# A change to a kernel

A Trainium2 kernel in raw Bass. Each change is traced through the code before it is run; then its result is given, and at the end why.

## The inputs

From the reference program:

~~~python
kernel_name = 'mk_conv_attn_hybrid_d2_conv_nchw256_r4_a270c8'
~~~

The reference program's inputs, by name, type and shape:

~~~text
x: float32 [4, 64, 16, 16]
L0_conv_ln2d_w: float32 [64]
L0_conv_ln2d_b: float32 [64]
L0_conv_inproj_w: float32 [64, 64]
L0_conv_inproj_b: float32 [64]
L0_conv_dw2d_w: float32 [64, 3, 3]
L0_conv_dw2d_b: float32 [64]
L0_conv_ssm_ln_w: float32 [64]
L0_conv_ssm_ln_b: float32 [64]
L0_conv_ssm_in_w: float32 [256, 64]
L0_conv_ssm_in_b: float32 [256]
L0_conv_ssm_dw_w: float32 [128, 3]
L0_conv_ssm_dw_b: float32 [128]
L0_conv_ssm_out_w: float32 [64, 128]
L0_conv_ssm_out_b: float32 [64]
L0_conv_outproj_w: float32 [64, 64]
L0_conv_outproj_b: float32 [64]
L1_attn_W_qkv: float32 [192, 64]
L1_attn_b_qkv: float32 [192]
L1_attn_kln_w: float32 [16, 1, 4]
L1_attn_kln_b: float32 [16, 1, 4]
L1_attn_vln_w: float32 [16, 1, 4]
L1_attn_vln_b: float32 [16, 1, 4]
L1_attn_W_proj: float32 [64, 64]
L1_attn_b_proj: float32 [64]
L1_ffn_Wg: float32 [64, 8]
L1_ffn_bg: float32 [8]
L1_ffn_W1: float32 [8, 64, 256]
L1_ffn_b1: float32 [8, 256]
L1_ffn_W2: float32 [8, 256, 64]
L1_ffn_b2: float32 [8, 64]
~~~

## The kernel

This version passes the check below. Parts that the changes do not touch are left out, as marked.

~~~python
from contextlib import ExitStack
import concourse.bass as bass
from concourse import mybir
F32 = mybir.dt.float32
F32R = mybir.dt.float32r
BF16 = mybir.dt.bfloat16
I32 = mybir.dt.int32
ALU = mybir.AluOpType
ACT = mybir.ActivationFunctionType
AX = mybir.AxisListType
LN_EPS_CONV = 1e-6
LN_EPS_TOKEN = 1e-5
STD_EPS_HEAD = 1e-5
TINY_VARIANCE = 1e-19
# ... lines 15 to 23 left out
def conv_attention_moe(nc: bass.Bass, a: dict, shapes: dict, out: bass.AP):
    B, C, H, W = shapes["x"]
    L = H * W
    P = 128
    PAIRS = B // 2
    T = L // P
    HID = shapes["L0_conv_ssm_in_w"][0] // 2
    HEADS, _, HC = shapes["L1_attn_kln_w"]
    E, _, FH = shapes["L1_ffn_W1"]
    CK = FH // P
# ... lines 34 to 36 left out
    PH = L + 2 * W
    assert 2 * C == P and HID == P and H == W and T == 2 and PAIRS == 2 and 2 * L == 512
    with ExitStack() as ctx:
        def sb(name, shape, dt=F32):
            return ctx.enter_context(nc.sbuf_tensor(name, shape, dt))
# ... lines 42 to 44 left out
            return ctx.enter_context(nc.semaphore(name))
        psT = ps("psT", [P, PAIRS, 512])
# ... lines 47 to 53 stand in the diff
        late = sb("late", [P, DW])
        x_sb = sb("x_sb", [P, PAIRS, L])
        w1_nat = sb("w1_nat", [P, E, FH])
        w2_sb = sb("w2_sb", [P, E * CK, C])
        in_raw = early[:, 0:P]
        vec = early[:, P:P + NVEC]
        sout_raw = ssm_in[:, 4, :]
# ... lines 61 to 71 left out
        warm = sb("warm", [P, 512], BF16)
        ident = sb("ident", [P, P])
# ... lines 74 to 84 left out
        kln_bL = sb("kln_bL", [P, 1])
        out_b = sb("out_b", [P, 1])
# ... lines 87 to 93 stand in the diff
        sout_w = sb("sout_w", [P, 3, P])
        sout_b = sb("sout_b", [P, 1])
        outproj_q = sb("outproj_q", [P, C])
# ... lines 97 to 99 left out
        kv_b = sb("kv_b", [P, 2 * P])
        w1_hl = sb("w1_hl", [P, E, FH], F32R)
# ... lines 102 to 111 stand in the diff
        y_sb = sb("y_sb", [P, PAIRS, L])
        gate_s = sb("gate_s", [P, PAIRS, 2, L])
# ... lines 114 to 120 left out
        x1 = sb("x1", [P, PAIRS, L])
        xa_c = sb("xa_c", [P, PAIRS, L])
# ... lines 123 to 139 left out
        t2 = sb("t2", [P, PAIRS, L])
# ... lines 141 to 165 left out
        hs = sb("hs", [P, RING, 2 * L])
        prod = sb("prod", [P, 4, L])
# ... lines 168 to 184 stand in the diff
            return ap.rearrange("p (q l) -> p q l", q=2)
        def cols(i, n=1):
            return vec[:, i:i + n]
        def hidden_bank(c):
            return (psA, psB)[c % 2][:, c // 2 % 2, :]
        def copies_bank(h):
            return (psM, psT)[h][:, h, :]
        block = ctx.enter_context(nc.Block())
        out_pairs = out.rearrange("(h q) c y x -> h (q c) (y x)", q=2)
# ... lines 194 to 204 stand in the diff
                sp.dma_start(out_pairs[h], fin[:, h, :]).then_inc(S["out_done"], 16)
            sp.wait_ge(S["out_done"], 16 * PAIRS)
        @block.gpsimd
        def _(pool):
            def identity():
                nc.gpsimd.memset(ident[:, :], 0.0).then_inc(S["ident0"], 1)
                pool.wait_ge(S["ident0"], 1)
                nc.gpsimd.affine_select(out=ident[:, :], in_=ident[:, :], compare_op=ALU.not_equal, fill=1.0, base=0,
                                        pattern=[[-1, P]], channel_multiplier=1).then_inc(S["ident_ok"], 1)
            def zero_borders():
                nc.gpsimd.memset(zpad[:, :, :, :], 0.0).then_inc(S["zeros_ok"], 1)
                nc.gpsimd.memset(u_sb[:, :, :, 0:1], 0.0).then_inc(S["zeros_ok"], 1)
                nc.gpsimd.memset(u_sb[:, :, :, PH - 1:PH], 0.0).then_inc(S["zeros_ok"], 1)
            def ones_everywhere():
                nc.gpsimd.memset(ones[:, :], 1.0).then_inc(S["ones_ok"], 1)
            def ones_in_first_row():
                nc.gpsimd.memset(first_row[:, :], 0.0).then_inc(S["row0"], 1)
                pool.wait_ge(S["row0"], 1)
                nc.gpsimd.memset(first_row[0:1, :], 1.0).then_inc(S["row_ok"], 1)
                pool.wait_ge(S["row_ok"], 1)
            def ones_beside_values():
                nc.gpsimd.memset(kv_n[:, :, :, 2 * P:2 * P + 1], 1.0).then_inc(S["ones_ok"], 1)
            def small_constants():
                nc.gpsimd.memset(minus_half[:, :], -0.5).then_inc(S["half_ok"], 1)
                nc.gpsimd.iota(rev8[:, :], pattern=[[-1, E]], base=E, channel_multiplier=0,
                               allow_small_or_imprecise_dtypes=True).then_inc(S["rev_ok"], 1)
            def mask_of_heads():
                hm = head_mask[:, :].rearrange("p (g d) -> p g d", d=HC)
                nc.gpsimd.memset(head_mask[:, :], 1.0 / L).then_inc(S["mask0"], 1)
                pool.wait_ge(S["mask0"], 1)
# ... lines 235 to 241 left out
            def gate_pickers():
# ... lines 243 to 250 left out
                for q in range(2):
                    nc.gpsimd.tensor_copy(pick_q[:, :, q, :], spread[:, :, q:q + 1].to_broadcast([6 * E, E, C]))\
                        .then_inc(S["pickq_ok"], 1)
                pool.wait_ge(S["pickq_ok"], 2)
            def identity_in_bf16():
                pool.wait_ge(S["ident_ok"], 1)
                nc.gpsimd.tensor_copy(ident_bf[:, :], ident[:, :]).then_inc(S["bf_ok"], 1)
            def ssm_out_weights():
                pool.wait_ge(S["early_in"], 16)
                pool.wait_ge(S["ssm_in"], 16)
                for tap, (fwd, bwd) in enumerate(((0, 2), (1, 1), (2, 0))):
                    for d, k in enumerate((fwd, bwd)):
                        nc.gpsimd.tensor_scalar(sout_w[:, tap, d * C:(d + 1) * C], sout_raw[:, d * C:(d + 1) * C],
                                                cols(V_SSM_DW + k), None, ALU.mult).then_inc(S["sout_w_ok"], 1)
            def wrap_columns(h):
                pool.wait_ge(S["u_ok"], h + 1)
                pool.wait_ge(S["zeros_ok"], 3)
                nc.gpsimd.tensor_copy(u_sb[:, h, :, 1:W], u_sb[:, h, :, L:L + W - 1]).then_inc(S["u_left"], 1)
                nc.gpsimd.tensor_copy(u_sb[:, h, :, L + W:L + 2 * W - 1],
                                      u_sb[:, h, :, W + 1:2 * W]).then_inc(S["u_right"], 1)
                pool.wait_ge(S["u_right"], h + 1)
            def bad_dirs(h, k):
                pool.wait_ge(S["dirs_ok"], 2 * h + k + 1)
                nc.gpsimd.tensor_scalar(dirs_bad[:, h, k, :], dirs[:, h, k, :], 0.0, 0.0, ALU.mult, ALU.add)\
                    .then_inc(S["dbad_ok"], 1)
                pool.wait_ge(S["dbad_ok"], 2 * h + k + 1)
            def bad_out(h):
                pool.wait_ge(S["o_ok"], h + 1)
                nc.gpsimd.tensor_scalar(o_bad[:, h, :], o_sb[:, h, :], 0.0, 0.0, ALU.mult, ALU.add)\
                    .then_inc(S["obad_ok"], 1)
# ... lines 281 to 297 stand in the diff
                if i % (E // 2) == 0:
                    pool.wait_ge(S["t2_ok"], h + 1)
                    nc.gpsimd.tensor_tensor(acc[:, h, 0, :], t2[:, h, :], prod[:, 0, :], ALU.add).then_inc(S["acc_ok"], 1)
                    nc.gpsimd.tensor_copy(acc[:, h, 1, :], prod[:, 1, :]).then_inc(S["acc_ok"], 1)
                else:
                    pool.wait_ge(S["acc_ok"], 2 * i)
                    nc.gpsimd.tensor_tensor(acc[:, h, :, :], acc[:, h, :, :], prod[:, 2 * i % 4:2 * i % 4 + 2, :],
                                            ALU.add).then_inc(S["acc_ok"], 2)
# ... lines 306 to 333 left out
            accumulate(6)
        @block.scalar
# ... lines 336 to 349 stand in the diff
                nc.scalar.activation(conv_diag[:, i, :], ident[:, :], ACT.Copy, scale=cols(V_CONV + PE_TAPS[i]))\
                    .then_inc(S["diag_ok"], 1)
            def in_weights():
                act.wait_ge(S["early_in"], 16)
                nc.scalar.activation(in_w[:, :], in_raw, ACT.Copy, scale=cols(V_LN0_W)).then_inc(S["in_w_ok"], 1)
            def in_bias():
# ... lines 356 to 367 stand in the diff
                nc.scalar.activation(ssm_w[:, :, :, :].rearrange("p g q o -> p (g q) o"), ssm_in[:, 0:4, :], ACT.Copy,
                                     scale=cols(V_LN1_W)).then_inc(S["ssm_w_ok"], 1)
            def ssm_biases():
                act.wait_ge(S["ssmb_ps"], 2)
                nc.scalar.activation(ssm_b[:, 0:1], psB[:, 1, 0:1], ACT.Identity, bias=cols(V_SSM_A_B))\
                             .then_inc(S["ssm_b_ok"], 1)
                nc.scalar.activation(ssm_b[:, 1:2], psB[:, 1, 1:2], ACT.Identity, bias=cols(V_SSM_G_B))\
                             .then_inc(S["ssm_b_ok"], 1)
                nc.scalar.activation(sout_b0[:, :], psB[:, 1, 2:3], ACT.Identity, bias=cols(V_SSM_OUT_B))\
# ... lines 377 to 380 left out
            def ssm_gate(h):
                act.wait_ge(S["ag_ps"], 2 * h + 1)
                act.wait_ge(S["ssm_b_ok"], 2)
                nc.scalar.activation(gate_s[:, h, :, :], per_q(psB[:, h, :]), ACT.Sigmoid, bias=ssm_b[:, 1:2])\
                    .then_inc(S["sig_ok"], 1)
            def w1_high(i):
                act.wait_ge(S["w1_in"], 16)
                nc.scalar.copy(w1_hl[:, 2 * i:2 * i + 2, :], w1_nat[:, 2 * i:2 * i + 2, :]).then_inc(S["w1h_ok"], 1)
            def gate_high():
                act.wait_ge(S["late_in"], 16)
                nc.scalar.copy(gate_hl[:, :], gate_w).then_inc(S["gateh_ok"], 1)
            def ssm_out(h, k):
                bank = (psA, psB)[k][:, h, :]
                act.wait_ge(S["dirs_ps"], 2 * h + k + 1)
                act.wait_ge(S["sout_b_ok"], 1)
                nc.scalar.activation(dirs[:, h, k, :], bank, ACT.Identity, bias=sout_b[:, 0:1],
                                     scale=1.0 / CLAMP).then_inc(S["dirs_ok"], 1)
# ... lines 398 to 410 left out
            def head_rstd(h):
                act.wait_ge(S["ss_ok"], h + 1)
                nc.scalar.activation(ss_ln[:, h, :], ss[:, h, :], ACT.Ln, scale=1.0 / (HC - 1),
                                     bias=TINY_VARIANCE).then_inc(S["ssln_ok"], 1)
# ... lines 415 to 417 left out
                nc.scalar.activation(std_ln[:, h, :], std[:, h, :], ACT.Ln, bias=STD_EPS_HEAD).then_inc(S["stdln_ok"], 1)
                act.wait_ge(S["stdln_ok"], h + 1)
                nc.scalar.activation(rinv[:, h, :], std_ln[:, h, :], ACT.Exp, scale=-1.0).then_inc(S["rinv_ok"], 1)
            def attention_weight(h):
                act.wait_ge(S["zT_ps"], 2 * h + 2)
                nc.scalar.copy(zT[:, h, :], psT[:, h, 0:P]).then_inc(S["zT_ok"], 1)
# ... lines 424 to 430 left out
            def token_high(h):
                act.wait_ge(S["xdup_ps"], h + 1)
                nc.scalar.copy(xh[:, h, :], copies_bank(h)).then_inc(S["xh_ok"], 1)
            def hidden_gelu(n):
# ... lines 435 to 437 left out
                nc.scalar.activation(hs[:, n % RING, :], hidden_bank(n), ACT.Gelu,
                                     bias=cols(V_B1 + n % (E * CK))).then_inc(S["h_ok"], 1)
            def gate_tanh(h):
                act.wait_ge(S["ld_ok"], h + 1)
                nc.scalar.activation(th[:, h, :, :], ld[:, h, :, :], ACT.Tanh, scale=0.5).then_inc(S["th_ok"], 1)
# ... lines 443 to 489 stand in the diff
            token_high(0)
            nc.scalar.preload_act_table_set("gelu_and_others")
# ... lines 492 to 529 left out
        @block.tensor
        def _(pe):
# ... lines 532 to 554 stand in the diff
                pe.wait_ge(S["early_in"], 16)
                pe.wait_ge(S["in_b_ok"], 1)
                for g in range(2):
                    m = nc.tensor.matmul(psB[:, 1, g:g + 1], ssm_in[:, 2 * g, :], cols(V_LN1_B), start=True, stop=True)
# ... lines 559 to 561 left out
            def convolution(h):
                pe.wait_ge(S["z_ok"], h + 1)
                for i, tap in enumerate(PE_TAPS):
                    dy, dx = divmod(tap, 3)
                    pe.wait_ge(S["diag_ok"], i + 1)
                    m = nc.tensor.matmul(psA[:, h, 0:L].rearrange("p (y x) -> p y x", x=W), conv_diag[:, i, :],
# ... lines 568 to 574 stand in the diff
                for g, bank in ((1, psB), (0, psA)):
                    for q in range(2):
                        m = nc.tensor.matmul(bank[:, h, q * L:(q + 1) * L], ssm_w[:, g, q, :], norm_c[:, h, :],
                                             start=True, stop=True)
                    m.then_inc(S["ag_ps"], 1)
            def raster(h):
                bank = per_q(psA[:, h, :])
                pe.wait_ge(S["u_ok"], h + 1)
                pe.wait_ge(S["sout_w_ok"], 6)
                nc.tensor.matmul(bank, sout_w[:, 1, :], u_sb[:, h, :, W:W + L], start=True, stop=False)
                nc.tensor.matmul(bank[:, :, 1:L], sout_w[:, 0, :], u_sb[:, h, :, W:W + L - 1], start=False, stop=False)
                nc.tensor.matmul(bank[:, :, 0:L - 1], sout_w[:, 2, :], u_sb[:, h, :, W + 1:W + L], start=False,
                                 stop=True).then_inc(S["dirs_ps"], 1)
            def column(h):
                bank = per_q(psB[:, h, :])
                nc.tensor.matmul(bank, sout_w[:, 1, :], u_sb[:, h, :, W:W + L], start=True, stop=False)
                pe.wait_ge(S["u_left"], h + 1)
                nc.tensor.matmul(bank, sout_w[:, 0, :], u_sb[:, h, :, 0:L], start=False, stop=False)
                pe.wait_ge(S["u_right"], h + 1)
                nc.tensor.matmul(bank, sout_w[:, 2, :], u_sb[:, h, :, 2 * W:2 * W + L], start=False,
                                 stop=True).then_inc(S["dirs_ps"], 1)
            def outproj(h):
                pe.wait_ge(S["late_in"], 16)
                pe.wait_ge(S["outq_ok"], 1)
                nc.tensor.matmul(psM[:, h, 0:L], outproj_w, y_sb[:, h, :], start=True, stop=False)
                for k in range(2):
                    pe.wait_ge(S["dclean_ok"], 2 * h + k + 1)
                    for q in range(2):
                        m = nc.tensor.matmul(psM[q * C:(q + 1) * C, h, 0:L], outproj_q[:, :],
                                             dirs[:, h, k, q * L:(q + 1) * L], start=False, stop=(k == 1))
                m.then_inc(S["out_ps"], 1)
            def kv_bias_products(h):
                pe.wait_ge(S["kvb_ok"], 1)
                pe.wait_ge(S["row_ok"], 1)
                pe.wait_ge(S["dsign_ok"], 2 * h + 1)
# ... lines 610 to 616 stand in the diff
                                         start=False, stop=(t == T - 1))
                m.then_inc(S["kv_ps"], 1)
            def head_products(h):
                pe.wait_ge(S["kvn_ok"], h + 1)
                pe.wait_ge(S["ones_ok"], 2)
                for t in range(T):
                    nc.tensor.matmul(psA[:, h, 0:P + 1], kv_n[:, h, t, 0:P], kv_n[:, h, t, P:2 * P + 1],
                                     start=(t == 0), stop=(t == T - 1))
                for t in range(T):
                    m = nc.tensor.matmul(psT[:, h, 0:P], ones[:, :], kv_n[:, h, t, P:2 * P],
                                         start=(t == 0), stop=(t == T - 1))
                m.then_inc(S["heads_ps"], 1)
            def query_product(h):
                pe.wait_ge(S["heads_ok"], h + 1)
                nc.tensor.matmul(psA[:, h, P:2 * P], heads[:, h, :], q_w, start=True, stop=True)
                nc.tensor.matmul(psA[:, h, 2 * P:2 * P + 1], heads[:, h, :], cols(V_Q_B), start=True,
                                 stop=True).then_inc(S["yq_ps"], 1)
            def proj_product(h):
                pe.wait_ge(S["yq_ok"], 2 * h + 2)
                nc.tensor.matmul(psT[:, h, 0:P], yq[:, h, 0:P], proj_w, start=True, stop=True).then_inc(S["zT_ps"], 1)
                nc.tensor.matmul(psT[:, h, P:P + 1], proj_w, yq[:, h, P:P + 1], start=True,
                                 stop=True).then_inc(S["zT_ps"], 1)
            def attention(h):
                pe.wait_ge(S["zT_ok"], h + 1)
# ... lines 641 to 647 stand in the diff
                m.then_inc(S["xdup_ps"], 1)
            def logits(h):
# ... lines 650 to 652 left out
                for g in range(4):
                    for x_part in (xh, xl):
                        m = nc.tensor.matmul(psT[:, h, E * g:E * (g + 1)], x_part[:, h, g * P:(g + 1) * P], gate_hl[:, :],
                                             start=(x_part is xh), stop=(x_part is xl))
                m.then_inc(S["lg_ps"], 1)
            def hidden(n):
# ... lines 659 to 661 left out
                if n <= 1:
                    pe.wait_ge(S["yq_ok"], 2 * n + 2)
                    pe.wait_ge(S["dsign_ok"], 2 * n + 2)
# ... lines 665 to 672 left out
            def output(n):
                bank, c0 = output_slot(n)
                if n == 0:
                    pe.wait_ge(S["w2_in"], 16)
# ... lines 677 to 687 left out
            def gate_rows(h):
                pe.wait_ge(S["w3_ok"], h + 1)
                pe.wait_ge(S["bf_ok"], 1)
# ... lines 691 to 695 left out
            def spread_gates(i):
                h = i // (E // 2)
                pe.wait_ge(S["w3T_ok"], h + 1)
                pe.wait_ge(S["pickq_ok"], 2)
                if i:
                    pe.wait_ge(S["wbc_ok"], i)
                for g in range(2):
                    pick = pick_q[:, 2 * i % E + g, :, :].rearrange("r q c -> r (q c)")
                    m = nc.tensor.matmul(psT[:, h, g * L:(g + 1) * L], pick, w3T[:, h, :], start=True, stop=True)
                m.then_inc(S["wbc_ps"], 1)
            pe.wait_ge(S["warm_ok"], 1)
            keep_clock(9)
# ... lines 708 to 742 stand in the diff
            keep_clock(1)
# ... lines 744 to 752 stand in the diff
            keep_clock(1)
            head_products(1)
# ... lines 755 to 758 left out
            proj_product(1)
            hidden(1)
# ... lines 761 to 767 stand in the diff
            gate_rows(0)
            hidden(4)
# ... lines 770 to 800 left out
            spread_gates(7)
            output(14)
# ... lines 803 to 837 stand in the diff
                z = zpad[:, h, dy:dy + H, dx:dx + W]
                y = y_sb[:, h, :].rearrange("p (y x) -> p y x", x=W)
                w = cols(V_CONV + dve_taps[i])
                if i == 0:
                    dve.wait_ge(S["early_in"], 16)
                    dve.wait_ge(S["z_ok"], h + 1)
                    nc.vector.tensor_scalar(y, z, w, cols(V_CONV_B), ALU.mult, ALU.add).then_inc(Q["taps"][h], 1)
                else:
                    dve.wait_ge(Q["taps"][h], i)
                    nc.vector.scalar_tensor_tensor(out=y, in0=z, scalar=w, in1=y, op0=ALU.mult, op1=ALU.add)\
                        .then_inc(Q["taps"][h], 1)
            def conv_sum(h):
                dve.wait_ge(Q["taps"][h], len(dve_taps))
                dve.wait_ge(S["conv_ps"], h + 1)
                nc.vector.tensor_tensor(y_sb[:, h, :], psA[:, h, 0:L], y_sb[:, h, :], ALU.add).then_inc(S["y_ok"], 1)
            by_head = kvT.rearrange("p (h d) -> p h d", d=HC)
            by_head_b = kv_bias.rearrange("p (h d) -> p h d", d=HC)
            def weight_sums():
                dve.wait_ge(S["late_in"], 16)
                nc.vector.tensor_scalar(outproj_q[:, :], outproj_dup, 0.25 * CLAMP, None, ALU.mult)\
                             .then_inc(S["outq_ok"], 1)
                nc.vector.tensor_reduce(kv_gsum[:, :], by_head, AX.X, ALU.add).then_inc(S["kvg_ok"], 1)
                nc.vector.tensor_reduce(kv_bsum[:, :], by_head_b, AX.X, ALU.add).then_inc(S["kvbg_ok"], 1)
            def gated_u(h):
                dve.wait_ge(S["ag_ps"], 2 * h + 2)
                dve.wait_ge(S["ssm_b_ok"], 2)
                dve.wait_ge(S["sig_ok"], h + 1)
                nc.vector.scalar_tensor_tensor(out=u_sb[:, h, :, W:W + L], in0=per_q(psA[:, h, :]), scalar=ssm_b[:, 0:1],
                                               in1=gate_s[:, h, :, :], op0=ALU.add, op1=ALU.mult).then_inc(S["u_ok"], 1)
# ... lines 867 to 877 left out
            def ln_weights():
# ... lines 879 to 885 left out
                nc.vector.tensor_scalar(ln_kv[:, :], ln_v[:, :], cols(V_KLN_W), None, ALU.mult).then_inc(S["lnkv_ok"], 1)
                nc.vector.tensor_scalar(ln_kbv[:, :], ln_v[:, :], cols(V_KLN_B), None, ALU.mult).then_inc(S["lnkv_ok"], 1)
            def gate_low():
                dve.wait_ge(S["gateh_ok"], 1)
                nc.vector.tensor_tensor(gate_hl[C:P, :], gate_w[C:P, :], gate_hl[C:P, :].bitcast(F32),
                                        ALU.subtract).then_inc(S["gatel_ok"], 1)
            def w1_low(i):
                dve.wait_ge(S["w1h_ok"], i + 1)
                rows, experts = slice(C, P), slice(2 * i, 2 * i + 2)
                nc.vector.tensor_tensor(w1_hl[rows, experts, :], w1_nat[rows, experts, :],
                                        w1_hl[rows, experts, :].bitcast(F32), ALU.subtract).then_inc(S["w1l_ok"], 1)
            def clean_dirs(h, k):
                dve.wait_ge(S["dirs_ok"], 2 * h + k + 1)
                dve.wait_ge(S["dsign_ok"], 2 * h + k + 1)
# ... lines 900 to 906 left out
            def residual(h):
# ... lines 908 to 912 left out
                dve.wait_ge(S["obad_ok"], h + 1)
# ... lines 914 to 920 stand in the diff
                dve.wait_ge(S["kvsq_ok"], h + 1)
                nc.vector.tensor_reduce(ss[:, h, :], kv_sq[:, h, :, :].rearrange("p t (h d) -> p (t h) d", d=HC),
                                        AX.X, ALU.add).then_inc(S["ss_ok"], 1)
            def kv_scaled(h):
                dve.wait_ge(S["rinv_ok"], h + 1)
                nc.vector.tensor_tensor(kv_n[:, h, :, 0:2 * P].rearrange("p t (h d) -> p t h d", d=HC),
                                        psA[:, h, :].rearrange("p (t h d) -> p t h d", t=T, d=HC),
                                        rinv[:, h, :].rearrange("p (t h) -> p t h", t=T).unsqueeze(3)
                                        .to_broadcast([P, T, 4 * HEADS, HC]), ALU.mult).then_inc(S["kvn_ok"], 1)
            def head_matrix(h):
# ... lines 931 to 934 left out
                nc.vector.tensor_tensor(heads1[:, h, :], psA[:, h, 0:P], ln_kv[:, :], ALU.mult).then_inc(S["h1_ok"], 1)
                nc.vector.tensor_tensor(heads3[:, h, :], psT[:, h, 0:P], ln_kbv[:, :], ALU.mult).then_inc(S["h3_ok"], 1)
                dve.wait_ge(S["ksum_ok"], h + 1)
                dve.wait_ge(S["h1_ok"], h + 1)
                nc.vector.scalar_tensor_tensor(out=heads2[:, h, :], in0=ln_vb[:, :], scalar=k_sum[:, h, :],
                                               in1=heads1[:, h, :], op0=ALU.mult, op1=ALU.add).then_inc(S["h2_ok"], 1)
# ... lines 941 to 944 left out
            def query_and_bias(h):
                dve.wait_ge(S["yq_ps"], h + 1)
                nc.vector.tensor_tensor(yq[:, h, 0:P], psA[:, h, P:2 * P], ident[:, :], ALU.add).then_inc(S["yq_ok"], 1)
                nc.vector.tensor_copy(yq[:, h, P:P + 1], psA[:, h, 2 * P:2 * P + 1]).then_inc(S["yq_ok"], 1)
# ... lines 949 to 951 left out
                nc.vector.tensor_tensor(t2[:, h, :], gelu_p[:, h, :], x1_xa[:, h, :], ALU.add).then_inc(S["t2_ok"], 1)
# ... lines 953 to 1004 left out
            def spread_out(i):
                h = i // (E // 2)
                dve.wait_ge(S["wbc_ps"], i + 1)
                nc.vector.tensor_copy(wbc[:, h, 2 * i % E:2 * i % E + 2, :], per_q(psT[:, h, :])).then_inc(S["wbc_ok"], 1)
            def gated(n):
# ... lines 1010 to 1015 left out
                nc.vector.scalar_tensor_tensor(out=prod[:, n % 4, :], in0=psM[:, bank, c0:c0 + L], scalar=cols(V_B2 + e),
                                               in1=wbc[:, h, e, :], op0=ALU.add, op1=ALU.mult).then_inc(S["prod_ok"], 1)
# ... lines 1018 to 1021 left out
            def first_pair_sum():
                dve.wait_ge(S["acc_ok"], E)
                nc.vector.tensor_tensor(fin[:, 0, :], acc[:, 0, 0, :], acc[:, 0, 1, :], ALU.add).then_inc(S["fin_ok"], 1)
            def last_experts():
# ... lines 1026 to 1028 left out
                nc.vector.tensor_tensor(part_sum[:, 0, :], acc[:, 1, 0, :], acc[:, 1, 1, :], ALU.add)\
# ... lines 1030 to 1032 left out
                nc.vector.tensor_tensor(part_sum[:, 1, :], part_sum[:, 0, :], prod[:, 2, :], ALU.add)\
                             .then_inc(S["psum_ok"], 1)
                gated(15)
# ... lines 1036 to 1086 stand in the diff
            query_and_bias(1)
            largest(0)
            second(0)
# ... lines 1090 to 1098 stand in the diff
            gated_pair(1)
            largest(1)
# ... lines 1101 to 1178 left out
~~~

## The check

Each version is built for the chip and then run in the instruction-level simulator with its race detector on. The run must end, and the outputs must be finite and agree with the reference within bounds. A version can fail by a data race, a semaphore race, a deadlock, NaN or inf, wrong values, a read of memory that it has not written, or a refusal by the build. The simulator fills memory that was never written with NaN and refuses most reads of bytes that still belong to an earlier tile.

## Change 1, to the kernel above

~~~diff
--- before.py
+++ after.py
@@ -47,7 +47,6 @@
         psM = ps("psM", [P, PAIRS, 512])
         psA = ps("psA", [P, PAIRS, 512])
         psB = ps("psB", [P, PAIRS, 512])
-        x_tok = sb("x_tok", [P, PAIRS, T, P])
         early = sb("early", [P, P + NVEC])
         ssm_in = sb("ssm_in", [P, 5, P])
         DW = 9 * P + C + 2 * E
@@ -87,7 +86,10 @@
         sout_b0 = sb("sout_b0", [P, 1])
         minus_half = sb("minus_half", [P, 4])
         rev8 = sb("rev8", [P, E])
+        center = sb("center", [P, P])
+        mean_of = sb("mean_of", [P, P])
         in_w = sb("in_w", [P, P])
+        z_w = sb("z_w", [P, P])
         in_b = sb("in_b", [P, 1])
         ssm_w = sb("ssm_w", [P, 2, 2, P])
         ssm_b = sb("ssm_b", [P, 2])
@@ -102,10 +104,12 @@
         gate_hl = sb("gate_hl", [P, E], F32R)
         st = sb("st", [P, PAIRS, 4, 6])
         mv = sb("mv", [P, PAIRS, 4, 2])
-        lnv = sb("lnv", [P, PAIRS, 4])
-        rstd = sb("rstd", [P, PAIRS, 4])
+        cen_sq = sb("cen_sq", [P, PAIRS, L])
+        lnv = sb("lnv", [P, PAIRS, L])
+        rstd = sb("rstd", [P, PAIRS, L])
+        z_n = sb("z_n", [P, PAIRS, L])
+        rstd4 = sb("rstd4", [P, PAIRS, 4])
         var_eps = sb("var_eps", [P, PAIRS, 4])
-        norm_t = sb("norm_t", [P, PAIRS, T, P])
         norm_d = sb("norm_d", [P, PAIRS, 2 * T, 2, C])
         norm_c = sb("norm_c", [P, PAIRS, L])
         zpad = sb("zpad", [P, PAIRS, H + 2, PADW])
@@ -168,17 +172,17 @@
         acc = sb("acc", [P, PAIRS, 2, L])
         part_sum = sb("part_sum", [P, 2, L])
         fin = sb("fin", [P, PAIRS, L])
-        names = """early_in ssm_in late_in xp_in w1_in w2_in
-            warm_ok ident0 ident_ok bf_ok zeros_ok pick0 pick_ok pickq_ok mask0 mask1 mask_ok ones_ok row0 row_ok rev_ok half_ok
+        names = """early_in ssm_in late_in w1_in w2_in
+            warm_ok mean_ok center_ok zw_ps z_w_ok ident0 ident_ok bf_ok zeros_ok pick0 pick_ok pickq_ok mask0 mask1 mask_ok ones_ok row0 row_ok rev_ok half_ok
             in_w_ok inb_ps in_b_ok diag_ok ssm_w_ok ssmb_ps ssm_b_ok sout_w_ok sout_b0_ok sout_b_ok
             out_b_ok outq_ok kvg_ok kvw_ok kvbg_ok kvb_ok lnv_ok lnkv_ok w1h_ok w1l_ok gateh_ok gatel_ok
             wbc_ps wbc_ok h_ps h_ok e_ps prod_ok acc_ok psum_ok fin_ok out_done""".split()
-        once_per_pair = """vare_ok z_ps z_ok conv_ps y_ok ag_ps sig_ok u_ok u_left u_right dirs_ps dirs_ok dsign_ok
+        once_per_pair = """vare_ok zn_ok z_ps z_ok conv_ps y_ok ag_ps sig_ok u_ok u_left u_right dirs_ps dirs_ok dsign_ok
             dbad_ok dlim_ok dclean_ok out_ps o_ok osign_ok obad_ok olim_ok oclean_ok x1_ok x1xa_ok kv_ps
             kvsq_ok ss_ok ssln_ok std_ok stdln_ok rinv_ok kvn_ok heads_ps ksum_ok h1_ok h2_ok h3_ok heads_ok yq_ps
             yq_ok zT_ps zT_ok zb_ok p_ps gelu_ok t2_ok xdup_ps xh_ok xl_ok lg_ps m12_ok ld_ok th_ok w3_ok w3T_ps
             w3T_ok""".split()
-        pair_names = "xt_in tT_ps t_stats t_mv t_lnv t_rstd t_norm cT_ps c_norm taps gate_chain".split()
+        pair_names = "x_in cen_ps sq_ok var_ps t_lnv t_rstd c_norm t2T_ps t2_stats t2_mv t2_rstd t2_norm taps gate_chain".split()
         S = {n: sem(n) for n in names + once_per_pair}
         Q = {n: [sem(f"{n}_{h}") for h in range(PAIRS)] for n in pair_names}
         def per_q(ap):
@@ -194,11 +198,10 @@
         @block.sync
         def _(sp):
             for h in range(PAIRS):
-                sp.dma_start(x_tok[:, h, :, :], a["x_tok"][:, h]).then_inc(Q["xt_in"][h], 16)
+                sp.dma_start(x_sb[:, h, :], a["x_chan"][:, h]).then_inc(Q["x_in"][h], 16)
             sp.dma_start(ssm_in[:, :, :], a["ssm"]).then_inc(S["ssm_in"], 16)
             sp.dma_start(late[:, :], a["late"]).then_inc(S["late_in"], 16)
             sp.dma_start(w1_nat[:, :, :], a["w1"]).then_inc(S["w1_in"], 16)
-            sp.dma_start(x_sb[:, :, :], a["x_chan"]).then_inc(S["xp_in"], 16)
             sp.dma_start(w2_sb[:, :, :], a["w2"]).then_inc(S["w2_in"], 16)
             for h in range(PAIRS):
                 sp.wait_ge(S["fin_ok"], h + 1)
@@ -281,17 +284,17 @@
                 pool.wait_ge(S["obad_ok"], h + 1)
             def attention_residual(h):
                 pool.wait_ge(S["x1_ok"], h + 1)
-                pool.wait_ge(Q["c_norm"][h], 3)
+                pool.wait_ge(Q["c_norm"][h], 2)
                 nc.gpsimd.tensor_tensor(x1_xa[:, h, :], x1[:, h, :], xa_c[:, h, :], ALU.add).then_inc(S["x1xa_ok"], 1)
                 pool.wait_ge(S["x1xa_ok"], h + 1)
             def token_rsqrt(h):
-                pool.wait_ge(Q["t_mv"][h], 4)
+                pool.wait_ge(Q["t2_mv"][h], 1)
                 pool.wait_ge(S["half_ok"], 1)
                 nc.gpsimd.tensor_scalar(var_eps[:, h, :], mv[:, h, :, 1], LN_EPS_TOKEN, None, ALU.add)\
                     .then_inc(S["vare_ok"], 1)
                 pool.wait_ge(S["vare_ok"], h + 1)
-                nc.gpsimd.tensor_tensor(rstd[:, h, :], var_eps[:, h, :], minus_half[:, :], ALU.pow)\
-                    .then_inc(Q["t_rstd"][h], 1)
+                nc.gpsimd.tensor_tensor(rstd4[:, h, :], var_eps[:, h, :], minus_half[:, :], ALU.pow)\
+                    .then_inc(Q["t2_rstd"][h], 1)
             def accumulate(i):
                 h = i // (E // 2)
                 pool.wait_ge(S["prod_ok"], 2 * i + 2)
@@ -336,14 +339,14 @@
         def _(act):
             act.dma_start(early[:, :], a["early"]).then_inc(S["early_in"], 16)
             nc.scalar.preload_act_table_set("natural_log_exp_and_others")
+            def center_squares(n, h):
+                act.wait_ge(Q["cen_ps"][h], n + 1)
+                nc.scalar.activation(cen_sq[:, h, :], psT[:, h, 0:L], ACT.Square).then_inc(Q["sq_ok"][h], 1)
             def rsqrt(n, h, eps):
-                act.wait_ge(Q["t_mv"][h], n + 1)
-                nc.scalar.activation(lnv[:, h, :], mv[:, h, :, 1], ACT.Ln, bias=eps).then_inc(Q["t_lnv"][h], 1)
+                act.wait_ge(Q["var_ps"][h], n + 1)
+                nc.scalar.activation(lnv[:, h, :], psT[:, h, L:2 * L], ACT.Ln, bias=eps).then_inc(Q["t_lnv"][h], 1)
                 act.wait_ge(Q["t_lnv"][h], n + 1)
                 nc.scalar.activation(rstd[:, h, :], lnv[:, h, :], ACT.Exp, scale=-0.5).then_inc(Q["t_rstd"][h], 1)
-            def norm_out(n, h, dst):
-                act.wait_ge(Q["cT_ps"][h], n + 1)
-                nc.scalar.copy(dst[:, h, :], psM[:, h, L:2 * L]).then_inc(Q["c_norm"][h], 1)
             def conv_diagonal(i):
                 act.wait_ge(S["early_in"], 16)
                 act.wait_ge(S["ident_ok"], 1)
@@ -356,12 +359,9 @@
                 act.wait_ge(S["inb_ps"], 1)
                 nc.scalar.activation(in_b[:, :], psB[:, 1, 3:4], ACT.Identity, bias=cols(V_IN_B))\
                              .then_inc(S["in_b_ok"], 1)
-            def in_out(h):
-                act.wait_ge(S["z_ps"], h + 1)
-                act.wait_ge(S["zeros_ok"], 1)
-                act.wait_ge(S["in_b_ok"], 1)
-                nc.scalar.activation(zpad[:, h, 1:H + 1, 1:W + 1], psM[:, h, 0:L].rearrange("p (y x) -> p y x", x=W),
-                                     ACT.Identity, bias=in_b[:, 0:1]).then_inc(S["z_ok"], 1)
+            def z_weights():
+                act.wait_ge(S["zw_ps"], 1)
+                nc.scalar.copy(z_w[:, :], psA[:, 1, 0:P]).then_inc(S["z_w_ok"], 1)
             def ssm_weights():
                 act.wait_ge(S["ssm_in"], 16)
                 act.wait_ge(S["early_in"], 16)
@@ -443,47 +443,46 @@
             conv_diagonal(0)
             in_weights()
             in_bias()
+            z_weights()
             conv_diagonal(1)
+            center_squares(0, 0)
             rsqrt(0, 0, LN_EPS_CONV)
+            center_squares(0, 1)
             rsqrt(0, 1, LN_EPS_CONV)
             conv_diagonal(2)
             conv_diagonal(3)
-            norm_out(0, 0, norm_c)
-            in_out(0)
             conv_diagonal(4)
-            norm_out(0, 1, norm_c)
             ssm_weights()
-            in_out(1)
             ssm_biases()
+            center_squares(1, 0)
             rsqrt(1, 0, LN_EPS_CONV)
             gate_high()
-            norm_out(1, 0, norm_c)
             nc.scalar.preload_act_table_set("sigmoid_and_others")
             ssm_gate(0)
             nc.scalar.preload_act_table_set("natural_log_exp_and_others")
             w1_high(0)
+            center_squares(1, 1)
             rsqrt(1, 1, LN_EPS_CONV)
             nc.scalar.preload_act_table_set("sigmoid_and_others")
-            norm_out(1, 1, norm_c)
             ssm_out(0, 0)
             ssm_out(0, 1)
             ssm_gate(1)
             w1_high(1)
             conv_out(0)
             nc.scalar.preload_act_table_set("natural_log_exp_and_others")
+            center_squares(2, 0)
             rsqrt(2, 0, LN_EPS_TOKEN)
             ssm_out(1, 0)
             ssm_out(1, 1)
-            norm_out(2, 0, xa_c)
             w1_high(2)
             squares(0)
             conv_out(1)
             head_rstd(0)
+            center_squares(2, 1)
             rsqrt(2, 1, LN_EPS_TOKEN)
             nc.scalar.preload_act_table_set("gelu_and_others")
             attention_weight(0)
             proj_gelu(0)
-            norm_out(2, 1, xa_c)
             nc.scalar.preload_act_table_set("natural_log_exp_and_others")
             squares(1)
             head_rstd(1)
@@ -532,23 +531,38 @@
             def keep_clock(n):
                 for _ in range(n):
                     nc.tensor.matmul(psB[:, 0, :], warm[:, 0:P], warm[:, :], start=True, stop=True)
-            def to_tokens(h, src, ready):
-                pe.wait_ge(S[ready], h + 1)
+            def centered(n, h, src):
+                pe.wait_ge(S["center_ok"], 1)
+                if n == 0:
+                    pe.wait_ge(Q["x_in"][h], 16)
+                elif n == 1:
+                    pe.wait_ge(S["y_ok"], h + 1)
+                else:
+                    pe.wait_ge(S["x1_ok"], h + 1)
+                nc.tensor.matmul(psT[:, h, 0:L], center[:, :], src[:, h, :], start=True, stop=True)\
+                             .then_inc(Q["cen_ps"][h], 1)
+            def variance(n, h):
+                pe.wait_ge(Q["sq_ok"][h], n + 1)
+                pe.wait_ge(S["mean_ok"], 4)
+                nc.tensor.matmul(psT[:, h, L:2 * L], mean_of[:, :], cen_sq[:, h, :], start=True, stop=True)\
+                             .then_inc(Q["var_ps"][h], 1)
+            def t2_to_tokens(h):
+                pe.wait_ge(S["t2_ok"], h + 1)
                 for t in range(T):
-                    m = nc.tensor.transpose(psT[:, h, t * P:(t + 1) * P], src[:, h, t * P:(t + 1) * P], ident[:, :])
-                m.then_inc(Q["tT_ps"][h], 1)
-            def to_channels(n, h):
-                for t in range(T):
-                    pe.wait_ge(Q["t_norm"][h], T * n + t + 1)
-                    m = nc.tensor.transpose(psM[:, h, L + t * P:L + (t + 1) * P], norm_t[:, h, t, :], ident[:, :])
-                m.then_inc(Q["cT_ps"][h], 1)
+                    m = nc.tensor.transpose(psT[:, h, t * P:(t + 1) * P], t2[:, h, t * P:(t + 1) * P], ident[:, :])
+                m.then_inc(Q["t2T_ps"][h], 1)
+            def z_weight_product():
+                pe.wait_ge(S["in_w_ok"], 1)
+                pe.wait_ge(S["center_ok"], 1)
+                nc.tensor.matmul(psA[:, 1, 0:P], center[:, :], in_w[:, :], start=True, stop=True)\
+                             .then_inc(S["zw_ps"], 1)
             def in_bias_product():
                 pe.wait_ge(S["early_in"], 16)
                 nc.tensor.matmul(psB[:, 1, 3:4], in_raw, cols(V_LN0_B), start=True, stop=True).then_inc(S["inb_ps"], 1)
             def in_product(h):
-                pe.wait_ge(Q["c_norm"][h], 1)
-                pe.wait_ge(S["in_w_ok"], 1)
-                nc.tensor.matmul(psM[:, h, 0:L], in_w[:, :], norm_c[:, h, :], start=True, stop=True)\
+                pe.wait_ge(Q["x_in"][h], 16)
+                pe.wait_ge(S["z_w_ok"], 1)
+                nc.tensor.matmul(psM[:, h, 0:L], z_w[:, :], x_sb[:, h, :], start=True, stop=True)\
                              .then_inc(S["z_ps"], 1)
             def ssm_bias_products():
                 pe.wait_ge(S["ssm_in"], 16)
@@ -568,7 +582,7 @@
                                          zpad[:, h, dy:dy + H, dx:dx + W], start=(i == 0), stop=(i == len(PE_TAPS) - 1))
                 m.then_inc(S["conv_ps"], 1)
             def ssm_products(h):
-                pe.wait_ge(Q["c_norm"][h], 2)
+                pe.wait_ge(Q["c_norm"][h], 1)
                 pe.wait_ge(S["ssm_w_ok"], 1)
                 pe.wait_ge(S["ssm_b_ok"], 2)
                 pe.wait_ge(S["sout_b0_ok"], 1)
@@ -610,7 +624,7 @@
                 nc.tensor.matmul(psA[:, h, :].rearrange("p (t n) -> p t n", t=T), first_row[:, :],
                                  kv_b[:, :].unsqueeze(1).to_broadcast([P, T, 2 * P]), start=True, stop=False)
             def keys_values(h):
-                pe.wait_ge(Q["c_norm"][h], 3)
+                pe.wait_ge(Q["c_norm"][h], 2)
                 pe.wait_ge(S["kvw_ok"], 1)
                 for t in range(T):
                     m = nc.tensor.matmul(psA[:, h, t * 2 * P:(t + 1) * 2 * P], xa_c[:, h, t * P:(t + 1) * P], kv_w[:, :],
@@ -641,7 +655,7 @@
                 nc.tensor.matmul(psM[:, h, 0:L], zT[:, h, :], xa_c[:, h, :], start=True, stop=True).then_inc(S["p_ps"], 1)
             def token_copies(h):
                 for t in range(T):
-                    pe.wait_ge(Q["t_norm"][h], T * 3 + (t + 1 if h == 0 else T))
+                    pe.wait_ge(Q["t2_norm"][h], t + 1 if h == 0 else T)
                     for q in range(2):
                         src = norm_d[:, h, q * T + t, :, :].rearrange("p a c -> p (a c)")
                         m = nc.tensor.transpose(copies_bank(h)[:, (q * T + t) * P:(q * T + t + 1) * P], src, ident[:, :])
@@ -708,35 +722,39 @@
             in_bias_product()
             keep_clock(6)
             pe.wait_ge(S["ident_ok"], 1)
-            to_channels(0, 0)
+            centered(0, 0, x_sb)
+            variance(0, 0)
+            z_weight_product()
             ssm_bias_products()
             in_product(0)
-            to_channels(0, 1)
+            centered(0, 1, x_sb)
+            variance(0, 1)
             convolution(0)
             in_product(1)
-            to_tokens(0, y_sb, "y_ok")
+            centered(1, 0, y_sb)
+            variance(1, 0)
             convolution(1)
-            to_channels(1, 0)
             keep_clock(2)
             ssm_products(0)
-            to_tokens(1, y_sb, "y_ok")
+            centered(1, 1, y_sb)
+            variance(1, 1)
             raster(0)
-            to_channels(1, 1)
             column(0)
             ssm_products(1)
             outproj(0)
             keep_clock(1)
             raster(1)
-            to_tokens(0, x1, "x1_ok")
+            centered(2, 0, x1)
+            variance(2, 0)
             column(1)
-            to_channels(2, 0)
             kv_bias_products(0)
             keep_clock(2)
             keys_values(0)
             outproj(1)
             kv_bias_products(1)
             keep_clock(6)
-            to_tokens(1, x1, "x1_ok")
+            centered(2, 1, x1)
+            variance(2, 1)
             head_products(0)
             keep_clock(6)
             query_product(0)
@@ -744,9 +762,8 @@
             proj_product(0)
             keep_clock(1)
             attention(0)
-            to_channels(2, 1)
             keep_clock(2)
-            to_tokens(0, t2, "t2_ok")
+            t2_to_tokens(0)
             keys_values(1)
             keep_clock(8)
             token_copies(0)
@@ -761,7 +778,7 @@
             attention(1)
             hidden(2)
             hidden(3)
-            to_tokens(1, t2, "t2_ok")
+            t2_to_tokens(1)
             output(1)
             output(2)
             output(3)
@@ -803,35 +820,48 @@
             output(15)
         @block.vector
         def _(dve):
-            def stats(n, h):
-                if n:
-                    dve.wait_ge(Q["tT_ps"][h], n)
-                    dve.wait_ge(Q["t_norm"][h], T * n)
-                else:
-                    dve.wait_ge(Q["xt_in"][h], 16)
+            def warm_tile():
+                nc.vector.memset(warm[:, :], 1.0).then_inc(S["warm_ok"], 1)
+            def z_out(h):
+                dve.wait_ge(S["z_ps"], h + 1)
+                dve.wait_ge(Q["t_rstd"][h], 1)
+                nc.vector.tensor_tensor(z_n[:, h, :], psM[:, h, 0:L], rstd[:, h, :], ALU.mult).then_inc(S["zn_ok"], 1)
+                dve.wait_ge(S["zn_ok"], h + 1)
+                dve.wait_ge(S["zeros_ok"], 1)
+                dve.wait_ge(S["in_b_ok"], 1)
+                nc.vector.tensor_scalar(zpad[:, h, 1:H + 1, 1:W + 1], z_n[:, h, :].rearrange("p (y x) -> p y x", x=W),
+                                        in_b[:, 0:1], None, ALU.add).then_inc(S["z_ok"], 1)
+            def normalise(n, h, dst):
+                dve.wait_ge(Q["t_rstd"][h], n + 1)
+                nc.vector.tensor_tensor(dst[:, h, :], psT[:, h, 0:L], rstd[:, h, :], ALU.mult)\
+                             .then_inc(Q["c_norm"][h], 1)
+            def centering():
+                dve.wait_ge(S["ident_ok"], 1)
+                dve.wait_ge(S["mean_ok"], 4)
+                nc.vector.tensor_tensor(center[:, :], ident[:, :], mean_of[:, :], ALU.subtract).then_inc(S["center_ok"], 1)
+            def mean_blocks():
+                for q in range(2):
+                    for r in range(2):
+                        nc.vector.memset(mean_of[q * C:(q + 1) * C, r * C:(r + 1) * C], 1.0 / C if q == r else 0.0)\
+                            .then_inc(S["mean_ok"], 1)
+            def stats(h):
+                dve.wait_ge(Q["t2T_ps"][h], 1)
                 for g in range(4):
-                    src = psT[:, h, g * C:(g + 1) * C] if n else x_tok[:, h, g // 2, g % 2 * C:(g % 2 + 1) * C]
-                    m = nc.vector.bn_stats(st[:, h, g, :], src)
-                m.then_inc(Q["t_stats"][h], 1)
-                dve.wait_ge(Q["t_stats"][h], n + 1)
+                    m = nc.vector.bn_stats(st[:, h, g, :], psT[:, h, g * C:(g + 1) * C])
+                m.then_inc(Q["t2_stats"][h], 1)
+                dve.wait_ge(Q["t2_stats"][h], 1)
                 for g in range(4):
                     m = nc.vector.bn_aggr(mv[:, h, g, :], st[:, h, g, :])
-                m.then_inc(Q["t_mv"][h], 1)
-            def normalise(n, h):
-                dve.wait_ge(Q["t_rstd"][h], n + 1)
-                if n:
-                    dve.wait_ge(Q["cT_ps"][h], n)
+                m.then_inc(Q["t2_mv"][h], 1)
+            def normalised_copies(h):
+                dve.wait_ge(Q["t2_rstd"][h], 1)
                 for g in range(4):
                     t, q = divmod(g, 2)
-                    src = psT[:, h, g * C:(g + 1) * C] if n else x_tok[:, h, t, q * C:(q + 1) * C]
-                    if n == 3:
-                        dst = norm_d[:, h, q * T + t, :, :]
-                        src = src.unsqueeze(1).to_broadcast([P, 2, C])
-                    else:
-                        dst = norm_t[:, h, t, q * C:(q + 1) * C]
-                    m = nc.vector.tensor_scalar(dst, src, mv[:, h, g, 0:1], rstd[:, h, g:g + 1], ALU.subtract, ALU.mult)
+                    src = psT[:, h, g * C:(g + 1) * C].unsqueeze(1).to_broadcast([P, 2, C])
+                    m = nc.vector.tensor_scalar(norm_d[:, h, q * T + t, :, :], src, mv[:, h, g, 0:1],
+                                                rstd4[:, h, g:g + 1], ALU.subtract, ALU.mult)
                     if q == 1:
-                        m.then_inc(Q["t_norm"][h], 1)
+                        m.then_inc(Q["t2_norm"][h], 1)
             dve_taps = [tap for tap in range(9) if tap not in PE_TAPS]
             def conv_tap(i, h):
                 dy, dx = divmod(dve_taps[i], 3)
@@ -914,7 +944,7 @@
                 nc.vector.copy_predicated(o_sb[:, h, :], o_bad[:, h, :].bitcast(I32), o_sign[:, h, :])\
                     .then_inc(S["oclean_ok"], 1)
                 dve.wait_ge(S["oclean_ok"], h + 1)
-                dve.wait_ge(S["xp_in"], 16)
+                dve.wait_ge(Q["x_in"][h], 16)
                 nc.vector.scalar_tensor_tensor(out=x1[:, h, :], in0=o_sb[:, h, :], scalar=CLAMP, in1=x_sb[:, h, :],
                                                op0=ALU.mult, op1=ALU.add).then_inc(S["x1_ok"], 1)
             def square_sums(h):
@@ -1036,51 +1066,47 @@
                 dve.wait_ge(S["psum_ok"], 2)
                 dve.wait_ge(S["prod_ok"], 16)
                 nc.vector.tensor_tensor(fin[:, 1, :], part_sum[:, 1, :], prod[:, 3, :], ALU.add).then_inc(S["fin_ok"], 1)
-            nc.vector.memset(warm[:, :], 1.0).then_inc(S["warm_ok"], 1)
-            stats(0, 0)
-            stats(0, 1)
-            normalise(0, 0)
-            normalise(0, 1)
+            warm_tile()
+            mean_blocks()
+            centering()
+            z_out(0)
+            z_out(1)
             weight_sums()
             conv_tap(0, 0)
             conv_tap(1, 0)
             conv_tap(2, 0)
             conv_tap(3, 0)
             conv_sum(0)
-            stats(1, 0)
             conv_tap(0, 1)
-            normalise(1, 0)
+            normalise(1, 0, norm_c)
             conv_tap(1, 1)
             conv_tap(2, 1)
             ln_weights()
             conv_tap(3, 1)
             conv_sum(1)
             gated_u(0)
-            stats(1, 1)
-            normalise(1, 1)
+            normalise(1, 1, norm_c)
             kv_weights()
             w1_low(0)
             clean_dirs(0, 0)
             clean_dirs(0, 1)
             gated_u(1)
             residual(0)
-            stats(2, 0)
-            normalise(2, 0)
+            normalise(2, 0, xa_c)
             w1_low(1)
             clean_dirs(1, 0)
             clean_dirs(1, 1)
             square_sums(0)
             residual(1)
             kv_scaled(0)
-            stats(2, 1)
             head_matrix(0)
             query_and_bias(0)
             gate_low()
-            normalise(2, 1)
+            normalise(2, 1, xa_c)
             tokens_after_attention(0)
-            stats(3, 0)
+            stats(0)
             square_sums(1)
-            normalise(3, 0)
+            normalised_copies(0)
             kv_scaled(1)
             token_low(0)
             head_matrix(1)
@@ -1090,9 +1116,9 @@
             tokens_after_attention(1)
             gate_parts(0)
             w1_low(2)
-            stats(3, 1)
+            stats(1)
             rows_out(0)
-            normalise(3, 1)
+            normalised_copies(1)
             w1_low(3)
             gated_pair(0)
             token_low(1)
~~~

### Trace

1. Inventory in diff order.
 - Buffers: `x_tok` and `norm_t` go. `center`, `mean_of`, `z_w` [P,P], `cen_sq`, `z_n` and `rstd4` come, and `lnv`/`rstd` grow to [P,PAIRS,L].
 - Semaphores: `xp_in` and the pair sets `xt_in tT_ps t_stats t_mv t_norm cT_ps` go. `mean_ok center_ok zw_ps z_w_ok zn_ok` and the pair sets `x_in cen_ps sq_ok var_ps t2T_ps t2_stats t2_mv t2_rstd t2_norm` come.
 - Sync: `x_sb` is loaded per pair on `x_in[h]`.
 - Pool: `c_norm` threshold 3 becomes 2; `token_rsqrt` uses `t2_mv`, `rstd4`, `t2_rstd`.
 - Scalar: `center_squares`, a new `rsqrt`, and `z_weights` come; `norm_out` and `in_out` go; the call list changes.
 - Tensor: `centered`, `variance`, `t2_to_tokens`, `z_weight_product`; `in_product` uses `z_w` and `x_sb`; the call list changes.
 - Vector: `mean_blocks`, `centering`, `z_out`, a new `normalise`, `stats(h)`, `normalised_copies`; the call list changes.

2. Space. The new SBUF rows per partition are three [P,128] fp32 (1.5 KiB), `cen_sq` and `z_n` (2 KiB each) and `lnv`/`rstd` (about 4 KiB together), against 2 KiB each freed by `x_tok` and `norm_t`. Growth is about 5.5 KiB. The total cannot be formed with lines left out; the growth is small.

3. Load of `x_sb`. `sp.dma_start(x_sb[:, h, :], a["x_chan"][:, h]).then_inc(Q["x_in"][h], 16)` gives each DMA its own semaphore, and readers wait for 16. The Trainium skill's DMA page says only the full 16 means all the data has landed, and both `centered(0,h)` and `in_product(h)` wait for it. `residual` waits `Q["x_in"][h]`, 16 in place of `xp_in`.

4. Constants. `mean_blocks` increments `mean_ok` four times over the four 64x64 blocks; the value is 1/64 where q == r and 0.0 otherwise. `centering` waits 4 and `ident_ok` 1, then writes `center = ident - mean_of`. Both inputs start at partition 0. Every byte of `center` and `mean_of` is written before `centered` (waits `center_ok`) or `variance` (waits `mean_ok` 4).

5. Arithmetic of z. `z_w` becomes center.T @ in_w, so `z_w.T @ x_sb` equals in_w.T applied to centred x. `z_out` multiplies by `rstd`, which is constant within each 64-partition block, then adds `in_b`. Does the scale commute with the weight? It does if `in_raw` is block-diagonal over q, which a single matmul over a pair of images needs in any case. The host packing is not printed.

6. First trips on the tensor queue. The printed calls are `in_bias_product()`, `keep_clock(6)`, the `ident_ok` wait, `centered(0, 0, x_sb)`, `variance(0, 0)`, `z_weight_product()`. `centered(0,0)` waits `center_ok` and `x_in[0]` ≥ 16, both supplied by Vector and a DMA, and raises `cen_ps[0]` to 1. `variance(0,0)` then issues `pe.wait_ge(Q["sq_ok"][h], n + 1)`, that is `sq_ok[0]` ≥ 1. Until that passes, the queue does not reach `z_weight_product`, whose matmul carries `.then_inc(S["zw_ps"], 1)`.

7. Who raises `sq_ok[0]`? Only `center_squares(n, 0)` on Scalar, by `.then_inc(Q["sq_ok"][h], 1)`. Its first call stands in this order: `conv_diagonal(0)`, `in_weights()`, `in_bias()`, `z_weights()`, `conv_diagonal(1)`, `center_squares(0, 0)`. What does Scalar need to get that far? `conv_diagonal(0)` needs `early_in` and `ident_ok`; `in_weights` needs `early_in`; `in_bias` needs `inb_ps` 1, which the tensor queue raised before `centered`. Then `z_weights` begins with `act.wait_ge(S["zw_ps"], 1)`.

8. Closing the loop. `zw_ps` starts at 0, and its one increment is in `z_weight_product`, which stands behind the tensor queue's wait for `sq_ok[0]`. `sq_ok[0]` starts at 0, and its first increment is behind Scalar's wait for `zw_ps`. Tensor waits for Scalar and Scalar for Tensor. Could a left-out line raise either? Both names are new in this diff, so untouched lines cannot name them, nor call the new functions. Could an engine pass its own wait? Each engine has one instruction stream, and the TensorE page limits its reordering to pulling LDWEIGHTS ahead of in-flight MATMULs; it does not carry the later matmul past a semaphore wait. The cycle stands on every schedule.

9. What the rest does then. Vector finishes `centering` and stops in `z_out(0)` at `z_ps` ≥ 1, since `in_product(0)` is behind the tensor wait. Sync stops at `fin_ok`. Nothing frees the pair.

10. Remaining places: bank reuse. `centered(1,0)` overwrites bank `psT[:,0]` after `y_ok` 1, which follows `z_ok` 1, which follows `t_rstd[0]` 1 and so the Ln read. `convolution(1)` overwrites `psA[:,1,0:P]` after `z_ok` 2, which lies after `z_w_ok` and so after the Scalar copy. `head_products(h)` writes `psT[:,h]` after `kvn_ok`, which lies behind `c_norm[h]` ≥ 2, so the last `normalise` read is over. No unordered access shows.

11. Remaining places: the last normalisation. `t2_norm[h]` gets one increment at g = 1 and one at g = 3; `token_copies` waits t+1 for h = 0 and 2 for h = 1, the latter because its bank is `psT[:,1]` itself. `token_rsqrt` waits `t2_mv` 1. The counts agree.

12. Later waits of the same kind. `variance(2,1)` precedes `head_products(0)`, and `center_squares(2,1)` follows `head_rstd(0)`, which needs `keys_values(0)`, an earlier tensor call. That pair does not cross; only the first one does.

13. Weighing. The one fault found is the crossed wait of `variance(0, 0)` and `z_weights()`, met near the start and certain on every schedule. No race, unwritten read or bad operand found precedes it. The forecast is that the run will not end: Tensor stays on `sq_ok[0]` ≥ 1 and Scalar on `zw_ps` ≥ 1.

Verdict before the run: it deadlocks (chance of passing: 3 in 100).

### Result

The version deadlocked.

~~~text
DeadlockException: Deadlock detected!
simulate(): machine quiescent with 6 timeline(s) still parked — deadlock:
  Core 0: PE waits for ACT, ACT waits for PE.
  Core 0: PE is stuck at I-449 (EventSemaphore, just before kernel.py:547): sq_ok_0 (Sem218) is 0 and must be >= 1. ACT I-199 (Activation, kernel.py:344) would add 1, but comes 3 instructions after I-194, where ACT is stuck; 2 more instructions would add to it.
  Core 0: ACT is stuck at I-194 (TensorCopy, kernel.py:364): zw_ps (Sem108) is 0 and must be >= 1. PE I-453 (Matmult, kernel.py:557) would add 1, but comes 3 instructions after I-449, where PE is stuck.
  Core 0: DVE is stuck at I-966 (EventSemaphore, just before kernel.py:828): z_ps (Sem159) is 0 and must be >= 1. PE I-462 (Matmult, kernel.py:565) would add 1, but comes 9 instructions after I-449, where PE is stuck; 1 more instruction would add to it.
  Core 0: PL is stuck at I-88 (EventSemaphore, just before kernel.py:271): u_ok (Sem165) is 0 and must be >= 1. DVE I-1021 (TensorScalarPtr, kernel.py:895) would add 1, but comes 33 instructions after I-966, where DVE is stuck; 1 more instruction would add to it.
  Core 0: SP is stuck at I-59 (DMACopy, kernel.py:208): fin_ok (Sem155) is 0 and must be >= 1. DVE I-1305 (TensorTensor, kernel.py:1054) would add 1, but comes 204 instructions after I-966, where DVE is stuck; 1 more instruction would add to it.
~~~

## Trying a fix

Steps 6 to 8 found this fault: PE I-449 waits for `sq_ok_0` ≥ 1 in `variance(0, 0)`, ACT I-194 for `zw_ps` ≥ 1 in `z_weights()`; their producers, ACT I-199 and PE I-453, stand behind them. Issuing `z_weight_product()` before that variance supplies `zw_ps`; DVE, PL and SP only follow.

~~~diff
--- before.py
+++ after.py
@@ -723,7 +723,7 @@
             keep_clock(6)
             pe.wait_ge(S["ident_ok"], 1)
+            z_weight_product()
             centered(0, 0, x_sb)
             variance(0, 0)
-            z_weight_product()
             ssm_bias_products()
             in_product(0)
~~~

`z_weight_product()` needs only `in_w_ok` and `center_ok`; Scalar raises the former before `z_weights()`, and Vector raises the latter before `z_out(0)`. Scalar then reaches `center_squares(0, 0)`. No count or buffer changes, and `psA[:, 1, 0:P]` stays unused until `convolution(1)`. The later printed variance and square pairs do not cross. What remains is a race, a wrong value or a left-out wait that the early stop hid. Chance of passing: 84 in 100.

The patched version passed the check.

The run confirms that the check passes with `z_weight_product()` ahead of `centered(0, 0, x_sb)`; the patched version was not run on a chip. The patch cures the fault: it moves one call and adds no wait. It gives up no part of the change; `centered(0, 0, x_sb)` now stands behind the wait for `in_w_ok`. By the code, moving `z_weights()` behind `center_squares(0, 0)` on Scalar would also break the cycle; no run tested it. The forecast's "stays unused until `convolution(1)`" is false: `z_weight_product()` writes that region and `z_weights()` reads it, both before `convolution(1)`.

## Why change 1 failed

The deciding rule is the one the message applies: a queue does not pass its own wait, so an increment behind the instruction where its engine is stuck is never made. Before the change, the first tensor call here, `to_channels(0, 0)`, waited for `t_norm`. Scalar's part in that, `rsqrt(0, 0, LN_EPS_CONV)`, stood behind no tensor product but the bias product already issued.

A chip would hang too (not run): the Trainium skill's page on debugging hangs lists unsatisfiable semaphore waits as a cause.

The trace in hindsight. The verdict before the run was right, and steps 6 to 8 decided it. The message also bears out step 9's stops, on Vector and Sync. The recount of step 2 gives the same 5.5 KiB. Step 5 rested on unprinted host packing; the patched version, whose arithmetic is the same, settles that the values stay within the bounds. Step 12 tried one later pair before saying "only the first one does"; the passing run bears that out. Steps 10 and 11 were not reached in the failing run; the patched version shows no fault there in the simulator.

To carry over. When a change adds a product on one engine and its copy-out on another, list both engines' call orders side by side, and check that no wait ahead of the product depends on an increment that comes after the copy-out.
